# Phase 1 of the decoder: the product with V on TensorE and the row reductions on VectorE are placed at other points of the pipelined step

A Trainium2 kernel in raw Bass, reviewed for correctness before it was run.

## The reference

~~~python
import numpy as np
import jax
import jax.numpy as jnp
def _softmax(x, axis=-1):
    return jax.nn.softmax(x, axis=axis)
def _gelu(x):
    return jax.nn.gelu(x, approximate=True)
def _silu(x):
    return jax.nn.silu(x)
def _sigmoid(x):
    return jax.nn.sigmoid(x)
def _layernorm(x, axis=-1, eps=1e-05):
    m = jnp.mean(x, axis=axis, keepdims=True)
    v = jnp.var(x, axis=axis, keepdims=True)
    return (x - m) / jnp.sqrt(v + eps)
def _scatter_add(tgt, idx, src, axis=0):
    return tgt.at[idx].add(src)
def _segment_sum(src, seg, n):
    return jax.ops.segment_sum(src, seg, n)
kernel_name = 'mk_decoder_preln_d1_seqx_r8_042cc9'
def setup_inputs(seed: int=0):
    np.random.seed(seed)
    _w = jnp.asarray
    def _rec_inputs():
        import jax
        import jax.numpy as jnp
        _rk = jax.random.key(seed)
        x = 7.22e-05 + 1 * jax.random.normal(jax.random.fold_in(_rk, 1), (64, 64, 256), jnp.float32)
        _lenS = 64 - jax.random.randint(jax.random.fold_in(_rk, 7), (64,), 0, max(1, 64 // 4) + 1, jnp.int32)
        _lenS2 = 64 - jax.random.randint(jax.random.fold_in(_rk, 8), (64,), 0, max(1, 64 // 4) + 1, jnp.int32)
        _ctx_2048P = jax.random.normal(jax.random.fold_in(_rk, 11), (64, 16, 256), jnp.float32)
        _ctx_2048c = jax.random.dirichlet(jax.random.fold_in(_rk, 511), 0.3 * jnp.ones((16,), jnp.float32), (64, 64))
        _ctx_2048t = jnp.einsum('bsk,bkd->bsd', _ctx_2048c, _ctx_2048P)
        _ctx_2048t = _ctx_2048t * jax.lax.rsqrt(jnp.mean(jnp.square(_ctx_2048t)) + 1e-12) * 0.953939
        ctx_2048 = 4.13588e-05 + 0.999923 * (_ctx_2048t + 0.3 * jax.random.normal(jax.random.fold_in(_rk, 611), (64, 64, 256), jnp.float32))
        return (x, ctx_2048)
    x, ctx_2048 = _rec_inputs()
    def _L0_attn_setup():
        import jax, jax.numpy as jnp
        import numpy as np
        import math
        HIDDEN = 256
        HEADS = 16
        HEAD_DIM = HIDDEN // HEADS
        SEQ = 256
        BATCH = 1
        THRESH = 0.7
        key = jax.random.key(seed)
        ks = jax.random.split(key, 9)
        init = lambda k, shape: jax.random.normal(k, shape, dtype=jnp.float32) * 0.02
        return {'hidden_states': jax.random.normal(ks[0], (BATCH, SEQ, HIDDEN), dtype=jnp.float32), 'Wq': init(ks[1], (HIDDEN, HIDDEN)), 'bq': jnp.zeros((HIDDEN,), jnp.float32), 'Wk': init(ks[2], (HIDDEN, HIDDEN)), 'bk': jnp.zeros((HIDDEN,), jnp.float32), 'Wv': init(ks[3], (HIDDEN, HIDDEN)), 'bv': jnp.zeros((HIDDEN,), jnp.float32), 'Wo': init(ks[4], (HIDDEN, HIDDEN)), 'bo': jnp.zeros((HIDDEN,), jnp.float32), 'truth_gate': jnp.full((1,), THRESH, jnp.float32), 'balance_gate': jnp.full((1,), THRESH, jnp.float32), 'order_gate': jnp.full((1,), THRESH, jnp.float32), 'justice_gate': jnp.full((1,), THRESH, jnp.float32), 'harmony_gate': jnp.full((1,), THRESH, jnp.float32)}
    _L0_attn_all = _L0_attn_setup()
    _L0_attn_in = {k: v for k, v in _L0_attn_all.items() if k in ('Wq', 'bq', 'Wk', 'bk', 'Wv', 'bv', 'Wo', 'bo', 'truth_gate', 'balance_gate', 'order_gate', 'justice_gate', 'harmony_gate')}
    del _L0_attn_all
    def _L0_xattn_setup():
        import jax, jax.numpy as jnp
        import numpy as np
        N_HEAD = 8
        key = jax.random.key(seed)
        k1, k2, k3 = jax.random.split(key, 3)
        B, D, L = (4, 128, 256)
        q = jax.random.normal(k1, (B, D, L), dtype=jnp.float32)
        k = jax.random.normal(k2, (B, D, L), dtype=jnp.float32)
        v = jax.random.normal(k3, (B, D, L), dtype=jnp.float32)
        gamma = jnp.ones((), dtype=jnp.float32)
        return {'q': q, 'k': k, 'v': v, 'gamma': gamma}
    _L0_xattn_all = _L0_xattn_setup()
    _L0_xattn_in = {k: v for k, v in _L0_xattn_all.items() if k in ('gamma',)}
    del _L0_xattn_all
    def _L0_ffn_setup():
        import jax, jax.numpy as jnp
        import numpy as np
        N_EXPERTS = 8
        TOP_K = 2
        D_MODEL = 256
        D_FF = 128
        BATCH, SEQ = (2, 256)
        def _trunc_normal(key, shape, fan_in):
            std = jnp.sqrt(1.0 / 3.0) / jnp.sqrt(float(fan_in))
            return jax.random.truncated_normal(key, -2.0, 2.0, shape, dtype=jnp.float32) * std
        key = jax.random.key(seed)
        kx, kr, k1, k2, k3 = jax.random.split(key, 5)
        x = jax.random.normal(kx, (BATCH, SEQ, D_MODEL), dtype=jnp.float32)
        router_w = jax.random.uniform(kr, (N_EXPERTS, D_MODEL), dtype=jnp.float32, minval=-1.0, maxval=1.0) / jnp.sqrt(float(D_MODEL))
        w1 = _trunc_normal(k1, (N_EXPERTS, D_MODEL, D_FF), D_MODEL)
        w2 = _trunc_normal(k2, (N_EXPERTS, D_MODEL, D_FF), D_MODEL)
        w3 = _trunc_normal(k3, (N_EXPERTS, D_FF, D_MODEL), D_FF)
        return {'x': x, 'router_w': router_w, 'w1': w1, 'w2': w2, 'w3': w3}
    _L0_ffn_all = _L0_ffn_setup()
    _L0_ffn_in = {k: v for k, v in _L0_ffn_all.items() if k in ('router_w', 'w1', 'w2', 'w3')}
    del _L0_ffn_all
    return {'x': x, 'ctx_2048': ctx_2048, 'L0_attn_Wq': _L0_attn_in['Wq'], 'L0_attn_bq': _L0_attn_in['bq'], 'L0_attn_Wk': _L0_attn_in['Wk'], 'L0_attn_bk': _L0_attn_in['bk'], 'L0_attn_Wv': _L0_attn_in['Wv'], 'L0_attn_bv': _L0_attn_in['bv'], 'L0_attn_Wo': _L0_attn_in['Wo'], 'L0_attn_bo': _L0_attn_in['bo'], 'L0_attn_truth_gate': _L0_attn_in['truth_gate'], 'L0_attn_balance_gate': _L0_attn_in['balance_gate'], 'L0_attn_order_gate': _L0_attn_in['order_gate'], 'L0_attn_justice_gate': _L0_attn_in['justice_gate'], 'L0_attn_harmony_gate': _L0_attn_in['harmony_gate'], 'L0_xattn_gamma': _L0_xattn_in['gamma'], 'L0_ffn_router_w': _L0_ffn_in['router_w'], 'L0_ffn_w1': _L0_ffn_in['w1'], 'L0_ffn_w2': _L0_ffn_in['w2'], 'L0_ffn_w3': _L0_ffn_in['w3']}
def reference(x, ctx_2048, L0_attn_Wq, L0_attn_bq, L0_attn_Wk, L0_attn_bk, L0_attn_Wv, L0_attn_bv, L0_attn_Wo, L0_attn_bo, L0_attn_truth_gate, L0_attn_balance_gate, L0_attn_order_gate, L0_attn_justice_gate, L0_attn_harmony_gate, L0_xattn_gamma, L0_ffn_router_w, L0_ffn_w1, L0_ffn_w2, L0_ffn_w3):
    import jax
    import jax.numpy as jnp
    def _L0_attn_ref(hidden_states, Wq, bq, Wk, bk, Wv, bv, Wo, bo, truth_gate, balance_gate, order_gate, justice_gate, harmony_gate):
        import jax, jax.numpy as jnp
        import numpy as np
        import math
        HIDDEN = 256
        HEADS = 16
        HEAD_DIM = HIDDEN // HEADS
        SEQ = 256
        BATCH = 1
        THRESH = 0.7
        B, S, D = hidden_states.shape
        H, hd = (HEADS, HEAD_DIM)
        def proj(W, b):
            return (hidden_states @ W.T + b).reshape(B, S, H, hd).transpose(0, 2, 1, 3)
        q, k, v = (proj(Wq, bq), proj(Wk, bk), proj(Wv, bv))
        scores = jnp.einsum('bhqd,bhkd->bhqk', q, k) / math.sqrt(hd)
        truth_penalty = jax.nn.sigmoid(truth_gate) * (jnp.linalg.norm(k, axis=-1, keepdims=True) * 0.01)
        logp = jax.nn.log_softmax(scores, axis=-1)
        entropy = -jnp.sum(jnp.exp(logp) * logp, axis=-1, keepdims=True)
        balance_adjustment = jax.nn.sigmoid(balance_gate) * (entropy / math.log(S) * 0.1)
        position_bias = jnp.arange(S, dtype=jnp.float32) / S
        order_bonus = jax.nn.sigmoid(order_gate) * (position_bias * 0.05)
        mean_score = scores.mean(axis=-1, keepdims=True)
        justice_adjustment = jax.nn.sigmoid(justice_gate) * ((mean_score - scores) * 0.1)
        smoothness = -jnp.abs(scores[..., 1:] - scores[..., :-1]).mean(axis=-1, keepdims=True)
        harmony_smooth = jax.nn.sigmoid(harmony_gate) * (smoothness * 0.1)
        scores = scores - truth_penalty + balance_adjustment + order_bonus + justice_adjustment + harmony_smooth
        attn = jax.nn.softmax(scores, axis=-1)
        out = jnp.einsum('bhqk,bhkd->bhqd', attn, v)
        out = out.transpose(0, 2, 1, 3).reshape(B, S, D)
        return out @ Wo.T + bo
    def _L0_xattn_ref(q, k, v, gamma):
        import jax, jax.numpy as jnp
        import numpy as np
        N_HEAD = 8
        B, Dq, Lq = q.shape
        Dv, Lk = (v.shape[-2], v.shape[-1])
        h = N_HEAD
        dq = Dq // h
        dv = Dv // h
        qh = q.reshape(B, h, dq, Lq)
        kh = k.reshape(B, h, dq, Lk)
        vh = v.reshape(B, h, dv, Lk)
        scale = 1.0 / jnp.sqrt(jnp.asarray(dq, dtype=q.dtype))
        qk = jnp.einsum('bhdq,bhdl->bhql', qh, kh) * scale
        sm = jax.nn.softmax(qk, axis=-1)
        ret = jnp.einsum('bhql,bhdl->bhdq', sm, vh)
        ret = ret.reshape(B, Dv, Lq)
        return gamma * ret
    def _L0_ffn_ref(x, router_w, w1, w2, w3):
        import jax, jax.numpy as jnp
        import numpy as np
        N_EXPERTS = 8
        TOP_K = 2
        D_MODEL = 256
        D_FF = 128
        BATCH, SEQ = (2, 256)
        def _trunc_normal(key, shape, fan_in):
            std = jnp.sqrt(1.0 / 3.0) / jnp.sqrt(float(fan_in))
            return jax.random.truncated_normal(key, -2.0, 2.0, shape, dtype=jnp.float32) * std
        B, S, D = x.shape
        xf = x.reshape(-1, D)
        n_tokens = xf.shape[0]
        logits = xf @ router_w.T
        topk_vals, topk_idx = jax.lax.top_k(logits, TOP_K)
        topk_weights = jax.nn.softmax(topk_vals, axis=-1)
        gate = jax.nn.silu(jnp.einsum('nd,edf->enf', xf, w1))
        value = jnp.einsum('nd,edf->enf', xf, w2)
        expert_out = jnp.einsum('enf,efd->end', gate * value, w3)
        tok = jnp.arange(n_tokens)[:, None]
        selected = expert_out[topk_idx, tok]
        out = jnp.sum(selected * topk_weights[..., None], axis=1)
        return out.reshape(B, S, D)
    x = x + _L0_attn_ref(_layernorm(x, axis=-1), L0_attn_Wq, L0_attn_bq, L0_attn_Wk, L0_attn_bk, L0_attn_Wv, L0_attn_bv, L0_attn_Wo, L0_attn_bo, L0_attn_truth_gate, L0_attn_balance_gate, L0_attn_order_gate, L0_attn_justice_gate, L0_attn_harmony_gate)
    x = x + _L0_xattn_ref(_layernorm(x, axis=-1), ctx_2048, ctx_2048, L0_xattn_gamma)
    x = x + _L0_ffn_ref(_layernorm(x, axis=-1), L0_ffn_router_w, L0_ffn_w1, L0_ffn_w2, L0_ffn_w3)
    return x
_drawn_inputs = setup_inputs
def setup_inputs(seed=0):
    import zlib
    import numpy as np
    out = dict(_drawn_inputs(seed))
    spreads = {'L0_attn_bq': (0.0, 0.8),
     'L0_attn_bk': (0.0, 0.8),
     'L0_attn_bv': (0.0, 0.1),
     'L0_attn_bo': (0.0, 0.1)}
    factors = {'L0_attn_Wq': 8.0, 'L0_attn_Wk': 8.0, 'L0_attn_Wv': 3.031}
    for name, (base, spread) in spreads.items():
        noise = np.random.default_rng([zlib.crc32(name.encode()), seed]).standard_normal(out[name].shape)
        drawn = base * np.exp(spread * noise) if base else spread * noise
        out[name] = jnp.asarray(drawn.astype(out[name].dtype))
    for name, factor in factors.items():
        out[name] = (out[name] * factor).astype(out[name].dtype)
    return out
~~~

## The kernel before

This version passed the check below.

Parts that the change does not touch are left out, as marked.

~~~python
import math
from contextlib import ExitStack
import concourse.bass as bass
from concourse import mybir
F32 = mybir.dt.float32
BF16 = mybir.dt.bfloat16
U32 = mybir.dt.uint32
ALU = mybir.AluOpType
ACT = mybir.ActivationFunctionType
AX_X = mybir.AxisListType.X
P = 128
EPS = 1e-5
class Link:
    def __init__(self, eng, sem):
        self.eng, self.sem, self.base, self.n = eng, sem, 0, 0
    def __call__(self, ins):
        ins.then_inc(self.sem, 1)
        self.n += 1
        self.eng.wait_ge(self.sem, self.base + self.n)
    def enter_loop(self):
        self.before = self.n
        self.n = 0
# ... lines 23 to 27 left out
def run_steps(eng, step, first, steady, end, unroll, link=None, per=0):
# ... lines 29 to 35 left out
    with eng.Fori(0, trips) as i:
        if link:
            link.at(i, per)
        for s in range(unroll):
            step(i * unroll + (lo + s), (lo + s) % unroll, True,
                 lambda n, off=0, s=s: i * (unroll // n) + (lo + s + off) // n)
    if link:
# ... lines 43 to 45 left out
def decoder_kernel(nc, t):
    B, S, D = t["x"].shape
    H, HD = 16, D // 16
    TILES = B * S // P
    ctx = ExitStack()
    def sbt(stack, name, shape, dt=F32):
        return stack.enter_context(nc.sbuf_tensor(name, shape, dt))
    def pst(stack, name, shape, dt=F32):
        return stack.enter_context(nc.psum_tensor(name, shape, dt))
    def sem(stack, name):
        return stack.enter_context(nc.semaphore(name))
    x1_dram = nc.dram_tensor("x1_scratch", [B * S, D], F32, kind="Internal").ap()
    x2_dram = nc.dram_tensor("x2_scratch", [B * S, D], F32, kind="Internal").ap()
    qp_dram = nc.dram_tensor("q_parts", [B, 8, 3, 8, D], BF16, kind="Internal").ap()
    o_dram = nc.dram_tensor("o_scratch", [B, 2, P, D], F32, kind="Internal").ap()
    kp_dram = nc.dram_tensor("k_parts", [B, 3, 8, 8, D], BF16, kind="Internal").ap()
# ... lines 62 to 81 left out
def phase1(nc, t, st, sbt, pst, sem, g):
    TILES, D = g["TILES"], g["D"]
# ... lines 84 to 109 left out
    s_sb = sb("s_sb", [P, 16, 64])
    dif = sb("dif", [P, 16, 63])
    dd = sb("dd", [P, 16, 64])
    e1 = sb("e1", [P, 16, 64])
    ed = sb("ed", [P, 16, 64])
    e2 = sb("e2", [P, 8, P])
    pT = sb("pT", [P, 8, P])
    rows = sb("rows", [P, 2, 16, 16])
    KN, ENT, SUM, ABS, MX, Z, RZ, SED, LNZ, KN2, W, T0 = range(12)
    T1, T2, T4 = T0 + 1, T0 + 2, T0 + 4
    att = sb("att", [P, D])
# ... lines 121 to 146 left out
    s_done, s_ready, max_ready, sum_done = sm("s_done"), sm("s_ready"), sm("max_ready"), sm("sum_done")
    dif_ready, d_ready, e1_ready, e2_ready, ed_ready = sm("dif_ready"), sm("d_ready"), sm("e1_ready"), sm("e2_ready"), sm("ed_ready")
    abs_done, z_ready, sed_done = sm("abs_done"), sm("z_ready"), sm("sed_done")
    logs_ready, w_arg, w_ready = sm("logs_ready"), sm("w_arg"), sm("w_ready")
    pT_done, pT_ready, o_done, att_ready = sm("pT_done"), sm("pT_ready"), sm("o_done"), sm("att_ready")
    aT_done, aT_ready, y_done, x1_ready = sm("aT_done"), sm("aT_ready"), sm("y_done"), sm("x1_ready")
    qp_ready = sm("qp_ready")
    rz_ready, xb_ready, pool_own = sm("rz_ready"), sm("xb_ready"), sm("pool_own")
    c_copied, c_rest, cp_ready = [sm(f"c_copied{i}") for i in range(2)], sm("c_rest_ready"), sm("cp_ready")
    x1_stored = [sm(f"x1_stored{i}") for i in range(2)]
    qp_stored = [sm(f"qp_stored{i}") for i in range(2)]
    cp_stored = [sm(f"cp_stored{i}") for i in range(4)]
    N_STEADY = (3, TILES - 5)
# ... lines 160 to 163 left out
    def _(sp):
# ... lines 165 to 172 left out
        for tile, name in ((bq, "bq"), (bk, "bk")):
            sp.dma_start(tile[:], t[name].rearrange("(c p) -> p c", p=P), allow_slow_non_contiguous=True).then_inc(small_in, 16)
        for tile, name in ((bv, "bv"), (bo, "bo")):
            a = t[name]
# ... lines 177 to 221 left out
    def _(pe):
# ... lines 223 to 251 left out
            for n in range(8):
                last = nc.tensor.transpose(ps_s[:, n // 4, (n % 4) * P:(n % 4 + 1) * P], e2[:, n, :], ident[:])
            last.then_inc(pT_done, 1)
        def transpose_att(u):
            pe.wait_ge(att_ready, u + 1)
            for kc in range(2):
                last = nc.tensor.transpose(ps_o[:, kc * P:(kc + 1) * P], att[:, kc * P:(kc + 1) * P], ident[:])
            last.then_inc(aT_done, 1)
        def project_out(u):
            pe.wait_ge(aT_ready, u + 1)
            for kc in range(2):
                last = nc.tensor.matmul(ps_o[:, 0:D], aT[:, kc, :], wo[:, kc, :], start=kc == 0, stop=kc == 1)
            last.then_inc(y_done, 1)
        def scores(u, s2, steady):
            pe.wait_ge(qk_ready, u + 1)
            if steady or u >= 1:
                pe.wait_ge(pT_ready, u)
            for m in range(2):
                for j in range(4):
                    for b in range(2):
                        last = nc.tensor.matmul(ps_s[64 * b:64 * b + 64, j, m * P:(m + 1) * P],
                                                qT[32 * j:32 * j + 32, s2, m, 64 * b:64 * b + 64],
                                                kT[32 * j:32 * j + 32, s2, m, b, :, :], start=True, stop=True)
            last.then_inc(s_done, 1)
        def norms(u, s2, steady):
            if steady or u + 1 < TILES:
                pe.wait_ge(hT_ready, u + 2)
            if steady or u >= 1:
                pe.wait_ge(kn_read, u)
            for m in range(2):
                last = nc.tensor.matmul(ps_x[:, 256 + 8 * m:264 + 8 * m], ksq[:, s2, m, :], cst[:, 2:10],
                                        start=True, stop=True)
            last.then_inc(kn_done, 1)
        def times_v(u, s2, steady):
            pe.wait_ge(v_ready, u + 1)
            pe.wait_ge(pT_ready, u + 1)
            if steady or u >= 1:
                pe.wait_ge(x1_ready, u)
            for n in range(8):
                for b in range(2):
                    last = nc.tensor.matmul(ps_o[64 * b:64 * b + 64, n * 34:(n + 1) * 34],
                                            pT[:, n, 64 * b:64 * b + 64], vblk[:, s2, b, n, :, :],
                                            start=True, stop=True)
            last.then_inc(o_done, 1)
        def step(u, s, steady, over):
            here, ahead, behind = (steady or 0 <= u < TILES), (steady or -1 <= u < TILES - 1), (steady or 1 <= u <= TILES)
            s2, n2 = s % 2, (s + 1) % 2
            if ahead:
                project_qk(u + 1, n2, steady)
            if here:
                weights(u)
            if ahead:
                project_v(u + 1, n2, steady)
            if behind:
                transpose_att(u - 1)
            if steady or u + 2 < TILES:
                transpose_x(u + 2, s2, steady)
            if behind:
                project_out(u - 1)
            if ahead:
                scores(u + 1, n2, steady)
                norms(u + 1, n2, steady)
            if here:
                times_v(u, s2, steady)
        pe.wait_ge(small_in, 12 * 16)
        pe.wait_ge(weights_in, 4 * 16)
        run_steps(pe, step, -2, N_STEADY, TILES + 1, 4)
    @block.scalar
    def _(act):
        link = Link(act, act_own)
        act.preload_act_table_set("natural_log_exp_and_others")
        act.wait_ge(small_in, 12 * 16)
        nc.scalar.activation(sig[:], gates[:], ACT.Exp, scale=-1.0).then_inc(sig_done, 1)
        act.wait_ge(setup_done, 1)
        nc.scalar.activation(coef[:, 5:6], coef[:, 5:6], ACT.Exp).then_inc(sig_done, 1)
        act.wait_ge(sig_done, 2)
        def evacuate_qk(m, n2):
            nc.scalar.activation(qT[:, n2, m, :], ps_qk[:, m, :], ACT.Identity, bias=bq[:, m:m + 1])
            for par in range(2):
                nc.scalar.activation(kT[:, n2, m, :, par, :], ps_qk[:, 2 + m, :].rearrange("p (b k) -> p b k", b=2),
                                     ACT.Identity, bias=bkm[:, m, par:par + 1], scale=cst[:, par:par + 1])
            return nc.scalar.activation(ksq[:, n2, m, :], ps_qk[:, 2 + m, :], ACT.Square, bias=bk[:, m:m + 1])
        def rsqrt(v, ready, u, done):
            act.wait_ge(ready, u + 1)
            link(nc.scalar.activation(v[:, 1:2], v[:, 0:1], ACT.Ln))
            nc.scalar.activation(v[:, 2:3], v[:, 1:2], ACT.Exp, scale=-0.5).then_inc(done, 1)
        def step(u, s, steady, over):
            s2, n2 = s % 2, (s + 1) % 2
            here, ahead, behind = (steady or 0 <= u < TILES), (steady or -1 <= u < TILES - 1), (steady or 1 <= u <= TILES)
            if here:
                act.wait_ge(s_done, u + 1)
                if steady or u >= 1:
                    act.wait_ge(dif_ready, u)
                    act.wait_ge(d_ready, u)
                    act.wait_ge(sum_done, u)
                nc.scalar.activation(s_sb[:].rearrange("p (j h) k -> p j (h k)", j=4), ps_s[:, :, 0:256], ACT.Copy,
                                     scale=1.0 / math.sqrt(16)).then_inc(s_ready, 1)
            if steady or 2 <= u <= TILES + 1:
                rsqrt(ln2[:, s2, :], var2_ready, u - 2, rs2_ready)
            if behind:
                act.wait_ge(c_rest, u)
                nc.scalar.activation(cp[:, (s - 1) % 4, 1, :], cr[:], ACT.Copy).then_inc(c_copied[1], 1)
            if here:
                act.wait_ge(c_loaded[s], over(4) * 16 + 16)
                if steady or u >= 4:
                    act.wait_ge(cp_stored[s], over(4) * 96)
                nc.scalar.activation(cp[:, s, 0, :], c[:, s, :], ACT.Copy).then_inc(c_copied[0], 1)
            if ahead:
                act.wait_ge(qk_done, u + 2)
                if steady or u >= 1:
                    act.wait_ge(kn_done, u)
                evacuate_qk(0, n2)
            if here:
                act.wait_ge(d_ready, u + 1)
                if steady or u >= 1:
                    act.wait_ge(pT_done, u)
                    act.wait_ge(ed_ready, u)
                    act.wait_ge(z_ready, u)
                nc.scalar.activation(e2[:].rearrange("p n k -> p (n k)"), dd[:].rearrange("p h k -> p (h k)"), ACT.Exp,
                                     scale=coef[:, 4:5]).then_inc(e2_ready, 1)
                nc.scalar.activation(e1[:], dd[:], ACT.Exp).then_inc(e1_ready, 1)
            if steady or u + 2 < TILES:
                rsqrt(ln_s[:, s2, :], var1_ready, u + 2, rs1_ready)
            if behind:
                act.wait_ge(w_arg, u)
                nc.scalar.activation(rows[:, n2, W, :], rows[:, n2, T4, :], ACT.Exp).then_inc(w_ready, 1)
            if here:
                act.wait_ge(pT_done, u + 1)
                if steady or u >= 1:
                    act.wait_ge(o_done, u)
                nc.scalar.activation(pT[:], ps_s[:, 0:2, :].rearrange("p a (n k) -> p (a n) k", k=P), ACT.Copy,
                                     scale=coef[:, 5:6]).then_inc(pT_ready, 1)
            if behind:
                act.wait_ge(aT_done, u)
                if steady or u >= 2:
                    act.wait_ge(y_done, u - 1)
                nc.scalar.activation(aT[:], ps_o[:, 0:256].rearrange("p (c t) -> p c t", c=2), ACT.Copy).then_inc(aT_ready, 1)
            if ahead:
                evacuate_qk(1, n2).then_inc(qk_ready, 1)
            if steady or u + 2 < TILES:
                act.wait_ge(xT_done, u + 3)
# ... lines 393 to 398 left out
            if here:
                act.wait_ge(z_ready, u + 1)
                link(nc.scalar.activation(rows[:, s2, LNZ, :], rows[:, s2, Z, :], ACT.Ln))
                act.wait_ge(kn_read, u + 1)
                link(nc.scalar.activation(rows[:, s2, KN, :], rows[:, s2, KN2, :], ACT.Ln))
                nc.scalar.activation(rows[:, s2, KN, :], rows[:, s2, KN, :], ACT.Exp, scale=0.5).then_inc(logs_ready, 1)
        run_steps(act, step, -2, N_STEADY, TILES + 2, 4, link, 4 * 4)
    @block.gpsimd
    def _(pool):
        link = Link(pool, pool_own)
        tt = nc.gpsimd.tensor_tensor
        def step(u, s, steady, over):
            s2, s4 = s % 2, s % 4
            here, behind = (steady or 0 <= u < TILES), (steady or 1 <= u <= TILES)
            R = rows[:, s2]
            if here:
                pool.wait_ge(s_ready, u + 1)
                pool.wait_ge(max_ready, u + 1)
                if steady or u >= 1:
                    pool.wait_ge(e1_ready, u)
                tt(dd[:], s_sb[:], bc(R[:, MX, :], 64), ALU.subtract).then_inc(d_ready, 1)
            if behind:
                Rb = rows[:, (s - 1) % 2]
                pool.wait_ge(rz_ready, u)
                pool.wait_ge(sed_done, u)
                pool.wait_ge(logs_ready, u)
                link(tt(Rb[:, ENT, :], Rb[:, RZ, :], Rb[:, SED, :], ALU.mult))
                link(tt(Rb[:, ENT, :], Rb[:, LNZ, :], Rb[:, ENT, :], ALU.subtract))
                link(tt(Rb[:, T0:T0 + 5, :], Rb[:, 0:5, :], cf[:], ALU.mult))
                link(tt(Rb[:, T0:T2, :], Rb[:, T0:T2, :], Rb[:, T2:T4, :], ALU.add))
                link(tt(Rb[:, T0, :], Rb[:, T0, :], Rb[:, T1, :], ALU.add))
                link(tt(Rb[:, T1, :], Rb[:, T4, :], Rb[:, T0, :], ALU.add))
                link(tt(Rb[:, T0, :], Rb[:, T0, :], Rb[:, T1, :], ALU.subtract))
                tt(Rb[:, T4, :], Rb[:, T0, :], Rb[:, T4, :], ALU.add).then_inc(w_arg, 1)
            if here:
                if steady or u >= 1:
                    pool.wait_ge(abs_done, u)
                tt(dif[:], s_sb[:, :, 1:64], s_sb[:, :, 0:63], ALU.subtract).then_inc(dif_ready, 1)
                pool.wait_ge(e1_ready, u + 1)
                pool.wait_ge(d_ready, u + 1)
                if steady or u >= 1:
                    pool.wait_ge(sed_done, u)
                tt(ed[:], e1[:], dd[:], ALU.mult).then_inc(ed_ready, 1)
            if behind:
                pool.wait_ge(c_copied[1], u)
                pool.wait_ge(c_rest, u)
                tt(cp[:, (s - 1) % 4, 2, :], cr[:], cp[:, (s - 1) % 4, 1, :], ALU.subtract).then_inc(cp_ready, 1)
            if here:
                pool.wait_ge(c_copied[0], u + 1)
                if steady or u >= 1:
                    pool.wait_ge(cp_ready, u)
                tt(cr[:], c[:, s, :], cp[:, s, 0, :], ALU.subtract).then_inc(c_rest, 1)
                pool.wait_ge(xhat_ready, u + 1)
                tt(x[:, s4, :], x[:, s4, :], bo[:], ALU.add).then_inc(xb_ready, 1)
        pool.wait_ge(small_in, 12 * 16)
        pool.wait_ge(setup_done, 1)
        run_steps(pool, step, 0, (4, TILES - 4), TILES + 1, 4, link, 4 * 7)
    @block.vector
    def _(dve):
        link = Link(dve, dve_own)
        link(nc.vector.memset(vblk[:], 0.0))
        nc.vector.memset(vblk[0:64, :, :, :, 0, 16:17], 1.0).then_inc(zeros_done, 1)
        nc.vector.memset(vblk[64:128, :, :, :, 1, 16:17], 1.0).then_inc(zeros_done, 1)
        dve.wait_ge(zeros_done, 2)
        dve.wait_ge(small_in, 12 * 16)
        link(nc.vector.tensor_copy(ident16[:], ident[:]))
        dve.wait_ge(sig_done, 1)
        link(nc.vector.tensor_scalar(sig[:], sig[:], 1.0, None, ALU.add))
        link(nc.vector.reciprocal(sig[:], sig[:]))
        for i, (gate, f) in enumerate(((0, -0.01), (1, 0.1 / math.log(64)), (3, 0.1 / 64), (4, -0.1 / 63))):
            link(nc.vector.tensor_scalar(coef[:, i:i + 1], sig[:, gate:gate + 1], f, None, ALU.mult))
        link(nc.vector.tensor_scalar(coef[:, 4:5], sig[:, 3:4], -0.1, 1.0, ALU.mult, ALU.add))
        for i in range(5):
            link(nc.vector.tensor_copy(cf[:, i, :], coef[:, i:i + 1].to_broadcast([P, 16])))
        link(nc.vector.tensor_scalar(coef[:, 5:6], cst[:, 10:11], sig[:, 2:3], 0.05, ALU.mult, ALU.mult))
        for par in range(2):
            link(nc.vector.tensor_scalar(bkm[:, :, par], bk[:], cst[:, par:par + 1], None, ALU.mult))
        nc.vector.tensor_scalar(bkm[:, :, 0], bk[:], cst[:, 0:1], None, ALU.mult).then_inc(setup_done, 1)
        dve.wait_ge(setup_done, 1)
        def ln_stats(src, stt, v, ready):
            link(nc.vector.bn_stats(stt[:, 0:6], src))
            dve.sem_inc(waits_met, 1)
            link(nc.vector.bn_aggr(stt[:, 6:8], stt[:, 0:6]))
            nc.vector.tensor_scalar(v[:, 0:1], stt[:, 7:8], EPS, None, ALU.add).then_inc(ready, 1)
        def ln_apply(dst, src, stt, v):
            link(nc.vector.scalar_tensor_tensor(out=v[:, 3:4], in0=v[:, 2:3], scalar=v[:, 2:3], in1=v[:, 0:1],
                                                op0=ALU.mult, op1=ALU.mult))
            link(nc.vector.tensor_scalar(v[:, 3:4], v[:, 3:4], -0.5, 1.5, ALU.mult, ALU.add))
            link(nc.vector.tensor_tensor(v[:, 3:4], v[:, 3:4], v[:, 2:3], ALU.mult))
            return nc.vector.tensor_scalar(dst, src, stt[:, 6:7], v[:, 3:4], ALU.subtract, ALU.mult)
        def step(u, s, steady, over):
            s2, n2 = s % 2, (s + 1) % 2
            here, ahead, behind = (steady or 0 <= u < TILES), (steady or -1 <= u < TILES - 1), (steady or 1 <= u <= TILES)
            ahead2 = steady or u + 2 < TILES
            R = rows[:, s2]
            if here:
                dve.wait_ge(s_ready, u + 1)
                nc.vector.tensor_reduce(R[:, MX, :], s_sb[:], AX_X, ALU.max).then_inc(max_ready, 1)
                nc.vector.tensor_reduce(R[:, SUM, :], s_sb[:], AX_X, ALU.add).then_inc(sum_done, 1)
                dve.wait_ge(kn_done, u + 1)
                if steady or u >= 2:
                    dve.wait_ge(logs_ready, u - 1)
                nc.vector.tensor_scalar(R[:, KN2, :].rearrange("p (j m r) -> p m j r", j=4, m=2),
                                        ps_x[:, 256:272].rearrange("p (m j r) -> p m j r", m=2, j=4), 1e-18, None,
                                        ALU.max).then_inc(kn_read, 1)
            if ahead2:
                s4 = (s + 2) % 4
                dve.wait_ge(x_loaded[s4], over(4, 2) * 16 + 16)
                if steady or u >= 0:
                    dve.wait_ge(rs1_ready, u + 1)
                ln_stats(x[:, s4, :], stats[:, s2, :], ln_s[:, s2, :], var1_ready)
            if here:
                dve.wait_ge(v_done, u + 1)
                if steady or u >= 2:
                    dve.wait_ge(o_done, u - 1)
                for par in range(2):
                    rr = slice(64 * par, 64 * par + 64)
                    for b in range(2):
                        o = vblk[rr, s2, b, :, par, 0:16].rearrange("p (j m) e -> p m j e", m=2)
                        i0 = ps_v[rr, b, :].rearrange("p (m j r e) -> p m j r e", m=2, j=4, r=2)[:, :, :, par]
                        i1 = bv[rr, :].rearrange("p (m j r e) -> p m j r e", m=2, j=4, r=2)[:, :, :, par]
                        ins = nc.vector.tensor_tensor(o, i0, i1, ALU.add)
                        if (par, b) != (1, 1):
                            link(ins)
                ins.then_inc(v_ready, 1)
            if ahead2:
                dve.wait_ge(rs1_ready, u + 3)
                dve.wait_ge(var1_ready, u + 3)
                if steady or u >= 0:
                    dve.wait_ge(xT_done, u + 1)
                ln_apply(xhat[:, s2, :], x[:, s4, :], stats[:, s2, :], ln_s[:, s2, :]).then_inc(xhat_ready, 1)
            if behind:
                dve.wait_ge(o_done, u)
                dve.wait_ge(w_ready, u)
                Rb = rows[:, n2]
                o = ps_o[:, 0:272].rearrange("p (h e) -> p h e", e=17)
                link(nc.vector.tensor_tensor(recw[:, 0, :], o[:, :, 16], Rb[:, W, :], ALU.mult))
                link(nc.vector.reciprocal(recw[:, 1, :], recw[:, 0, :]))
                link(nc.vector.tensor_tensor(recw[:, 1, :], recw[:, 1, :], Rb[:, W, :], ALU.mult))
                for m in range(2):
                    om = o.rearrange("p (j m r) e -> p m j r e", j=4, m=2)[:, m, :, :, 0:16]
                    rm = recw[:, 1, :].rearrange("p (j m r) -> p m j r", j=4, m=2)[:, m].unsqueeze(3).to_broadcast([P, 4, 2, 16])
                    am = att[:, m * P:(m + 1) * P].rearrange("p (j r e) -> p j r e", j=4, r=2)
                    ins = nc.vector.tensor_tensor(am, om, rm, ALU.mult)
                    if m == 0:
                        link(ins)
                ins.then_inc(att_ready, 1)
            if steady or 2 <= u <= TILES + 1:
                dve.wait_ge(rs2_ready, u - 1)
                dve.wait_ge(var2_ready, u - 1)
                link(ln_apply(q[:], x1[:, s2, :], stats2[:, s2, :], ln2[:, s2, :]))
                if steady or u >= 4:
                    dve.wait_ge(qp_stored[s2], over(2, -2) * 96)
                link(nc.vector.tensor_copy(qp[:, s2, 0, :], q[:]))
                link(nc.vector.tensor_tensor(r[:], q[:], qp[:, s2, 0, :], ALU.subtract))
                link(nc.vector.tensor_copy(qp[:, s2, 1, :], r[:]))
                nc.vector.tensor_tensor(qp[:, s2, 2, :], r[:], qp[:, s2, 1, :], ALU.subtract).then_inc(qp_ready, 1)
            if here:
                dve.wait_ge(e1_ready, u + 1)
                nc.vector.tensor_reduce(R[:, Z, :], e1[:], AX_X, ALU.add).then_inc(z_ready, 1)
                dve.wait_ge(z_ready, u + 1)
                nc.vector.reciprocal(R[:, RZ, :], R[:, Z, :]).then_inc(rz_ready, 1)
            if here:
                dve.wait_ge(dif_ready, u + 1)
                nc.vector.tensor_reduce(R[:, ABS, :], dif[:], AX_X, ALU.add, apply_absolute_value=True).then_inc(abs_done, 1)
            if behind:
                sx = (s - 1) % 4
                dve.wait_ge(y_done, u)
                dve.wait_ge(xb_ready, u)
                if steady or u >= 3:
                    dve.wait_ge(x1_stored[n2], over(2, -1) * 16)
                link(nc.vector.tensor_tensor(x1[:, n2, :], ps_o[:, 0:D], x[:, sx, :], ALU.add))
                nc.vector.bn_stats(stats2[:, n2, 0:6], x1[:, n2, :]).then_inc(x1_ready, 1)
                dve.wait_ge(x1_ready, u)
                dve.sem_inc(waits_met, 1)
                link(nc.vector.bn_aggr(stats2[:, n2, 6:8], stats2[:, n2, 0:6]))
                nc.vector.tensor_scalar(ln2[:, n2, 0:1], stats2[:, n2, 7:8], EPS, None, ALU.add).then_inc(var2_ready, 1)
            if here:
                dve.wait_ge(ed_ready, u + 1)
                nc.vector.tensor_reduce(R[:, SED, :], ed[:], AX_X, ALU.add).then_inc(sed_done, 1)
        PER = 4 + 2 + 3 + 3 + 2 + 4 + 3
        run_steps(dve, step, -2, N_STEADY, TILES + 2, 4, link, 4 * PER)
def phase2(nc, t, st, sbt, pst, sem, g):
    B, S, D = g["B"], g["S"], g["D"]
    HX = 8
    ident16, gamma = g["ident16"], g["gamma"]
    x1_dram, x2_dram, qp_dram, kp_dram, o_dram = (g[k] for k in ("x1_dram", "x2_dram", "qp_dram", "kp_dram", "o_dram"))
    SCALE = 1.0 / math.sqrt(S // HX)
    PAIRS = B // 2
    def sb(name, shape, dt=F32):
        return sbt(st, name, shape, dt)
    def sm(name):
        return sem(st, name)
    ks = sb("ks", [P, 4, HX, D], BF16)
    qs = sb("qs", [P, 4, HX, D], BF16)
    vT = sb("vT", [P, 4, 2, 64])
    vaug = sb("vaug", [P, 4, 2, HX, 32])
    mx = sb("mx", [P, 2, 16])
    mp = sb("mp", [P, 2, 48], BF16)
    mr = sb("mr", [P, 2, 16])
    mT = sb("mT", [48, 2, P], BF16)
    pr = sb("pr", [P, 2, 4, 2, D])
    o_sb = sb("o_sb", [P, 2, 2, D])
    num = sb("num", [P, 2, D])
    den = sb("den", [P, 2, D])
    r0 = sb("r0", [P, D])
    ra = sb("ra", [P, D])
    lnd = sb("lnd", [P, D])
    ones, twos, minus, gammas = sb("ones", [P, D]), sb("twos", [P, D]), sb("minus", [P, 16]), sb("gammas", [P, D])
    x1 = sb("x1_in", [P, 2, D])
    x2 = sb("x2_tile", [P, 2, D])
    ps_s = pst(st, "ps2_s", [P, 2, 2, D])
    ps_t = pst(st, "ps2_t", [P, 2, 2, 2, D])
    ps_o = pst(st, "ps2_o", [P, 2, D])
    ps_m = pst(st, "ps2_m", [P, P * 4], BF16)
    zero_done, ones_done = sm("zero_done"), sm("ones_done")
    act_own, pool_own, r0_ready = sm("act2_own"), sm("pool2_own"), sm("r0_ready")
    dve_own = sm("dve2_own")
    waits_met, sp_waits_met = sm("waits2_met"), sm("sp_waits_met")
    kq_loaded = [sm(f"kq_loaded{i}") for i in range(4)]
    v_loaded = [sm(f"v_loaded{i}") for i in range(2)]
    m_loaded = [sm(f"m_loaded{i}") for i in range(4)]
    x1_loaded = [sm(f"x1_loaded{i}") for i in range(2)]
    o_moved = [sm(f"o_moved{i}") for i in range(4)]
    o_stored = [sm(f"o_stored{i}") for i in range(2)]
    x2_stored = [sm(f"x2_stored{i}") for i in range(2)]
    s_ready, max_done, mp_ready, mT_done, mT_ready = sm("s2_ready"), sm("max2_done"), sm("mp_ready"), sm("mT_done"), sm("mT_ready")
    st_ready, exp_done, pv_done, o_ready = sm("st_ready"), sm("exp_done"), sm("pv_done"), sm("o_ready")
    vaug_ready, x2_ready = sm("vaug_ready"), sm("x2_ready")
    STEADY = (7, B - 5)
# ... lines 629 to 687 left out
    def _(pe):
# ... lines 689 to 700 left out
        def step(b, s, steady, over):
# ... lines 702 to 707 left out
            for p in range(4):
                if here:
# ... lines 710 to 712 left out
                    for h in (2 * p, 2 * p + 1):
                        for lc in range(2):
                            last = nc.tensor.matmul(ps_t[:, p % 2, h % 2, lc, :], ks[:, s, h, lc * P:(lc + 1) * P],
                                                    qs[:, s, h, :], start=True, stop=True)
                    last.then_inc(st_ready, 1)
                if ahead:
                    for h in (2 * p, 2 * p + 1):
# ... lines 720 to 722 left out
                        for c in range(2):
                            last = nc.tensor.matmul(ps_s[:, h % 2, c, :], qs[0:96, sa, h, c * P:(c + 1) * P],
                                                    ks[0:96, sa, h, :], start=True, stop=True)
                        last.then_inc(s_ready, 1)
                if p == 0 and (steady or 1 <= b <= B):
# ... lines 728 to 778 left out
    def _(pool):
# ... lines 780 to 788 left out
        def step(b, s, steady, over):
# ... lines 790 to 796 left out
            if s % 2 == 1 and (steady or 3 <= b < B + 2):
# ... lines 798 to 805 left out
                if steady or b >= 7:
                    pool.wait_ge(x2_stored[p], over(4, -3) * 16)
                tt(x2[:, p, :], ra[:], x1[:, p, :], ALU.add).then_inc(x2_ready, 1)
                pool.wait_ge(x2_ready, over(2, -1))
        run_steps(pool, step, -2, STEADY, B + 2, 4, link, 2 * 5)
    @block.vector
    def _(dve):
# ... lines 813 to 817 left out
        def step(b, s, steady, over):
            if steady or b + 2 < B:
                n = (s + 2) % 2
                for h in range(HX):
                    dve.wait_ge(s_ready, 8 * (b + 2) + h + 1)
                    nc.vector.tensor_reduce(mx[:, n, 2 * h:2 * h + 2], ps_s[:, h % 2, :, :], AX_X, ALU.max).then_inc(max_done, 1)
                dve.wait_ge(max_done, 8 * (b + 2) + 8)
                if steady or b >= 0:
# ... lines 826 to 833 left out
def phase3(nc, t, st, sbt, pst, sem, g):
    D = g["D"]
    E, TOK, BL = 8, 512, 4
    T = g["B"] * g["S"] // TOK
# ... lines 838 to 873 left out
    STEADY = (1, T - 1)
    block = st.enter_context(nc.Block())
    @block.sync
    def _(sp):
        def rows(ap, k):
            return ap[bass.ds(k * TOK, TOK), :].rearrange("(n p) d -> p n d", p=P)
        def step(k, s, steady, over):
            if steady or k + 1 < T:
                n = (s + 1) % 2
                if steady or k >= 1:
                    sp.wait_ge(acc_done, 8 * (k - 1) + 1)
                sp.dma_start(x[:, n, :, :], rows(x2_dram, k + 1)).then_inc(x_loaded[n], 16)
            if steady or k >= 1:
                sp.wait_ge(acc_done, 8 * k)
                sp.dma_start(rows(out, k - 1), acc[:, (s - 1) % 2, :, :]).then_inc(stored[(s - 1) % 2], 16)
        run_steps(sp, step, -1, STEADY, T + 1, 2)
        for i in range(2):
            sp.wait_ge(stored[i], 16 * (T // 2))
    @block.tensor
    def _(pe):
# ... lines 894 to 908 left out
        def expert_out(k, e, steady):
# ... lines 910 to 913 left out
            for bl in range(BL):
                last = nc.tensor.matmul(ps_y[:, bl, :], hh[:, e % 2, bl * P:(bl + 1) * P], w3[:, e, :],
                                        start=True, stop=True)
            last.then_inc(y_done, 1)
        def step(k, s, steady, over):
# ... lines 919 to 942 left out
    def _(act):
        link = Link(act, act_own)
        def step(k, s, steady, over):
            here, ahead = (steady or 0 <= k < T), (steady or k + 1 < T)
            n2 = (s + 1) % 2
            for e in range(E):
                if here:
# ... lines 950 to 959 left out
                if ahead and e == 4:
                    for kc in range(2):
                        act.wait_ge(xT_done, 2 * (k + 1) + kc + 1)
                        if kc == 0 and (steady or k >= 1):
                            act.wait_ge(gv_done, 8 * k)
                        nc.scalar.activation(xnT[:, n2, kc, :], ps_x[:], ACT.Copy).then_inc(xT_ready, 1)
                if ahead and e == 6:
                    act.wait_ge(dl_ready, k + 2)
# ... lines 968 to 971 left out
    def _(dve):
        link = Link(dve, own)
        def add_expert(k, s, e, steady):
# ... lines 975 to 982 left out
            for bl in range(BL):
                before = x[:, s, bl, :] if e == 0 else acc[:, s, bl, :]
                ins = nc.vector.scalar_tensor_tensor(out=acc[:, s, bl, :], in0=ps_y[:, bl, :],
                                                     scalar=wt[:, s, bl, e:e + 1], in1=before,
                                                     op0=ALU.mult, op1=ALU.add)
                if bl < BL - 1:
                    link(ins)
            ins.then_inc(acc_done, 1)
        def step(k, s, steady, over):
            here, ahead = (steady or 0 <= k < T), (steady or k + 1 < T)
            n2 = (s + 1) % 2
            for e in range(E):
                if here:
# ... lines 996 to 1005 left out
                if ahead and e == 1:
                    dve.wait_ge(x_loaded[n2], ((k + 1) // 2 + 1) * 16 if not steady else (k + 1 - n2) * 8 + 16)
                    for n in range(BL):
                        link(nc.vector.bn_stats(stats[:, n, :], x[:, n2, n, :]))
                    for n in range(BL):
                        dve.sem_inc(waits_met, 1)
                        link(nc.vector.bn_aggr(mv[:, n, :], stats[:, n, :]))
                    nc.vector.tensor_scalar(v3[:, 0, :], mv[:, :, 1], EPS, None, ALU.add).then_inc(var_ready, 1)
                if ahead and e == 3:
                    dve.wait_ge(rs_ready, k + 2)
                    dve.wait_ge(var_ready, k + 2)
                    link(nc.vector.tensor_tensor(v3[:, 3, :], v3[:, 2, :], v3[:, 2, :], ALU.mult))
                    link(nc.vector.tensor_tensor(v3[:, 3, :], v3[:, 3, :], v3[:, 0, :], ALU.mult))
                    link(nc.vector.tensor_scalar(v3[:, 3, :], v3[:, 3, :], -0.5, 1.5, ALU.mult, ALU.add))
                    link(nc.vector.tensor_tensor(v3[:, 3, :], v3[:, 3, :], v3[:, 2, :], ALU.mult))
                    if steady or k >= 0:
                        dve.wait_ge(xT_done, 2 * k + 2)
                    for n in range(BL):
                        ins = nc.vector.tensor_scalar(xn[:, n, :], x[:, n2, n, :], mv[:, n, 0:1], v3[:, 3, n:n + 1],
                                                      ALU.subtract, ALU.mult)
                        if n < BL - 1:
# ... lines 1027 to 1039 left out
                if ahead and e == 7:
                    dve.wait_ge(tw_ready, 2 * (k + 2))
                    for n in range(BL):
                        for j, dst in ((0, wt[:, n2, n, :]), (1, wtb[:, n, :])):
                            link(nc.vector.tensor_scalar(dst, iota8[:], idf[:, n, j:j + 1], dl[:, 1 + j, n:n + 1],
                                                         ALU.is_equal, ALU.mult))
                    nc.vector.tensor_tensor(wt[:, n2, :, :], wt[:, n2, :, :], wtb[:], ALU.add).then_inc(wt_ready, 1)
        dve.wait_ge(ffn_in, 5 * 16)
        run_steps(dve, step, -1, STEADY, T + 1, 2, link, 2 * (8 * 4 + 8 + 4 + 3 + 1 + 8 + 1 + 8))
def kernel(**inputs):
# ... lines 1050 to 1053 left out
    B, S, D = a["x"].shape
# ... lines 1055 to 1061 left out
    arrays = {
# ... lines 1063 to 1070 left out
        "iota8": np.tile(np.arange(8, dtype=np.float32), (P, 1)),
# ... lines 1072 to 1074 left out
    for name, v in arrays.items():
        v = np.ascontiguousarray(v)
        feeds["in_" + name] = v
        t[name] = nc.dram_tensor("in_" + name, v.shape, mybir.dt.from_np(v.dtype), kind="ExternalInput").ap()
    t["out"] = nc.dram_tensor("out_x", (B, S, D), F32, kind="ExternalOutput").ap()
# ... lines 1080 to 1083 left out
~~~

## The change

The change loosens the software pipeline of phase 1 so that engines wait less on each other inside a step. TensorE issues `times_v` for the previous tile after the next tile's Q/K projection. VectorE takes the row maximum first, then the previous tile's `ABS` and `SED` sums, and leaves `Z` and its reciprocal to the end of the step. The arithmetic, buffers and semaphores stay the same.

~~~diff
--- before.py
+++ after.py
@@ -297,8 +297,10 @@
             here, ahead, behind = (steady or 0 <= u < TILES), (steady or -1 <= u < TILES - 1), (steady or 1 <= u <= TILES)
             s2, n2 = s % 2, (s + 1) % 2
             if ahead:
                 project_qk(u + 1, n2, steady)
+            if behind:
+                times_v(u - 1, n2, steady)
             if here:
                 weights(u)
             if ahead:
                 project_v(u + 1, n2, steady)
@@ -310,10 +312,8 @@
                 project_out(u - 1)
             if ahead:
                 scores(u + 1, n2, steady)
                 norms(u + 1, n2, steady)
-            if here:
-                times_v(u, s2, steady)
         pe.wait_ge(small_in, 12 * 16)
         pe.wait_ge(weights_in, 4 * 16)
         run_steps(pe, step, -2, N_STEADY, TILES + 1, 4)
     @block.scalar
@@ -493,8 +493,15 @@
             R = rows[:, s2]
             if here:
                 dve.wait_ge(s_ready, u + 1)
                 nc.vector.tensor_reduce(R[:, MX, :], s_sb[:], AX_X, ALU.max).then_inc(max_ready, 1)
+            if behind:
+                dve.wait_ge(dif_ready, u)
+                nc.vector.tensor_reduce(rows[:, n2, ABS, :], dif[:], AX_X, ALU.add, apply_absolute_value=True)\
+                    .then_inc(abs_done, 1)
+                dve.wait_ge(ed_ready, u)
+                nc.vector.tensor_reduce(rows[:, n2, SED, :], ed[:], AX_X, ALU.add).then_inc(sed_done, 1)
+            if here:
                 nc.vector.tensor_reduce(R[:, SUM, :], s_sb[:], AX_X, ALU.add).then_inc(sum_done, 1)
                 dve.wait_ge(kn_done, u + 1)
                 if steady or u >= 2:
                     dve.wait_ge(logs_ready, u - 1)
@@ -552,16 +559,8 @@
                 link(nc.vector.tensor_copy(qp[:, s2, 0, :], q[:]))
                 link(nc.vector.tensor_tensor(r[:], q[:], qp[:, s2, 0, :], ALU.subtract))
                 link(nc.vector.tensor_copy(qp[:, s2, 1, :], r[:]))
                 nc.vector.tensor_tensor(qp[:, s2, 2, :], r[:], qp[:, s2, 1, :], ALU.subtract).then_inc(qp_ready, 1)
-            if here:
-                dve.wait_ge(e1_ready, u + 1)
-                nc.vector.tensor_reduce(R[:, Z, :], e1[:], AX_X, ALU.add).then_inc(z_ready, 1)
-                dve.wait_ge(z_ready, u + 1)
-                nc.vector.reciprocal(R[:, RZ, :], R[:, Z, :]).then_inc(rz_ready, 1)
-            if here:
-                dve.wait_ge(dif_ready, u + 1)
-                nc.vector.tensor_reduce(R[:, ABS, :], dif[:], AX_X, ALU.add, apply_absolute_value=True).then_inc(abs_done, 1)
             if behind:
                 sx = (s - 1) % 4
                 dve.wait_ge(y_done, u)
                 dve.wait_ge(xb_ready, u)
@@ -573,10 +572,12 @@
                 dve.sem_inc(waits_met, 1)
                 link(nc.vector.bn_aggr(stats2[:, n2, 6:8], stats2[:, n2, 0:6]))
                 nc.vector.tensor_scalar(ln2[:, n2, 0:1], stats2[:, n2, 7:8], EPS, None, ALU.add).then_inc(var2_ready, 1)
             if here:
-                dve.wait_ge(ed_ready, u + 1)
-                nc.vector.tensor_reduce(R[:, SED, :], ed[:], AX_X, ALU.add).then_inc(sed_done, 1)
+                dve.wait_ge(e1_ready, u + 1)
+                nc.vector.tensor_reduce(R[:, Z, :], e1[:], AX_X, ALU.add).then_inc(z_ready, 1)
+                dve.wait_ge(z_ready, u + 1)
+                nc.vector.reciprocal(R[:, RZ, :], R[:, Z, :]).then_inc(rz_ready, 1)
         PER = 4 + 2 + 3 + 3 + 2 + 4 + 3
         run_steps(dve, step, -2, N_STEADY, TILES + 2, 4, link, 4 * PER)
 def phase2(nc, t, st, sbt, pst, sem, g):
     B, S, D = g["B"], g["S"], g["D"]
~~~

## The check

The check is the build for the chip, then a run in the instruction-level simulator with its race detector on. The run must end, and the outputs must be finite and agree with the reference within bounds. The ways it can end:

A. it passes
B. a data race: two accesses to the same memory (SBUF, PSUM or DRAM) that nothing orders, a PSUM bank conflict among them
C. a semaphore race: a wait that different increments can meet, or an increment or clear that is not ordered with a wait and can change what the wait sees
D. deadlock or hang: instructions wait on each other for ever, whether the build finds the cycle, the simulator stops, or the run times out
E. NaN or inf turns up in an output or on the way
F. wrong values: finite, but they differ from the reference by more than the check allows
G. a read of memory that was never written or still holds another tile's data, or an access out of bounds
H. the build refuses the kernel: no space, an operand or instruction that the hardware rules do not allow, or a check of the builder such as low-precision accumulation
I. the chip stops the program with an error

## The review, before the run

With `TILES` = 32, a step is written as u below.

**Counts and indices.** `times_v(u - 1, n2, steady)` runs for u = 1..32, so 32 `o_done` increments remain. `n2` is the parity of u-1, so `vblk[:, s2, ...]` is the right slot. `ABS` and `SED` go to `rows[:, n2, ...]` for u = 1..32, which VectorE reaches because its steps end at `TILES + 2`. No `link` call moved, and a steady VectorE step still has 2+3+3+4+7+2 = 21, equal to `PER`.

**Deadlock.** In step u, `max(u)` needs only `s_ready`. `SED(u-1)` needs `ed_ready, u` from Pool step u-1. Pool's log block needs `sed_done, u` from VectorE step u, after a max that does not depend on that block. `times_v(u-1)` needs `pT_ready, u`, `v_ready, u` and `x1_ready, u-1`, all from step u-1. ScalarE's `pT(u)` needs `o_done, u`, and TensorE issues that product before `weights(u)`. `Z(u)` comes last on VectorE, and ScalarE asks for it only at `LNZ`. No cycle is found.

**PSUM.** `ps_o` still passes in turn through `o_done`, `att_ready`, `aT_done`, `aT_ready`, `y_done` and `x1_ready`. `project_qk(u+1)` now precedes `times_v(u-1)`, but `scores(u)` has already waited for `qk_ready, u+1` and `norms(u)` for `hT_ready, u+2`. The `KN2` read of `ps_x` still precedes `xhat_ready`, and `transpose_x`, whose waits are not shown, must have that before reading `xhat`.

**SBUF across engines.**
- `pT` is rewritten after `o_done, u`.
- `vblk` is rewritten after `o_done, u-1`.
- `s_sb` is rewritten after `dif_ready`, `d_ready` and `sum_done`.
- `dif` is rewritten after `abs_done`, and `ed` after `sed_done`.
- `e1` is rewritten after `ed_ready` and `z_ready`.
- Pool reads `ABS` under `sed_done`, which VectorE issues after `ABS`, as before.
- Row slots of tile u-2 are free, because Pool's `dif(u-1)` follows its log block.

**Pool against itself on `dd`, the least trusted place.** `dd` has one buffer. Pool reads it in `tt(ed[:], e1[:], dd[:], ALU.mult)` and rewrites it in the next step with `tt(dd[:], s_sb[:], ...)`. The waits before the rewrite are `s_ready, u+1`, `max_ready, u+1` and `e1_ready, u`. None of them names `ed_ready`.

Formerly `SED(u-1)` stood at the end of VectorE step u-1, behind `dve.wait_ge(ed_ready, u)`. `max(u)` followed it, so `max_ready, u+1` carried the completion of `ed(u-1)` back to Pool. Now `max(u)` runs before that wait, and the edge is gone.

For u >= 2 a side path remains. After `ed(u-1)` Pool issues `cp[..., 2, :]` and waits for `cp_ready, u-1`, which covers `ed(u-1)` if completion in program order is credited.

For u = 1 that path is absent, since step 0 has no `behind` block and the `cp_ready` wait starts at u = 1. `s_ready, 2` carries `dif_ready, 1` and `d_ready, 1`, both from Pool instructions before `ed(0)`. `e1_ready, 1` comes from an input of `ed(0)`. `max_ready, 2` follows `Z(0)`, which waits only for `e1_ready, 1`. Nothing orders the read by `ed(0)` before the write by `dd(1)` except Pool's issue order.

Whether the detector accepts issue order here decides the result. On silicon each Q7 core keeps its own 16 partitions in order, so the values should survive. The Trainium skill's GPSIMD page says, however, that consecutive Pool instructions are no barrier between cores. The code itself waits on Pool's own completion for this kind of reuse: `pool.wait_ge(cp_ready, u)` before `cr` is rewritten, and `pool.wait_ge(x2_ready, ...)` after `ra` is read in phase 2. That suggests a write after an unfinished read on the same engine is reported.

**Numerics and build.** Operands, shapes and dtypes are unchanged.

Chances: A 0.37, B 0.51, C 0.02, D 0.05, E 0.01, F 0.02, G 0.01, H 0.01, I 0.00.

Forecast: B

## The result

The version failed with a data race.

~~~text
RaceCondition: Single-core race (core 0)
WRITE(dd) without proper synchronization with prior op READ(dd) which is Pool instruction #8, but this WRITE is only synchronized with Pool instructions through #7.
Prior Instruction I-2194 :  PL TensorTensor wait:S[d_ready]>=1 out=[dt.float32@ed_set:[[1024, 128], [1, 1024]]] in=[dt.float32@e1_set:[[1024, 128], [1, 1024]], dt.float32@dd_set:[[1024, 128], [1, 1024]]] op=AluOpType.mult  update:S[ed_ready]++1
Current Instruction I-2202 :  PL TensorTensor wait:S[e1_ready]>=1 out=[dt.float32@dd_set:[[1024, 128], [1, 1024]]] in=[dt.float32@s_sb_set:[[1024, 128], [1, 1024]], dt.float32@rows_set+320:[[512, 128], [1, 16], [0, 64]]] op=AluOpType.subtract  update:S[d_ready]++1
~~~

## The repair

A later version passed the same check. Against the failing version:

~~~diff
--- before.py
+++ after.py
@@ -410,18 +410,19 @@
         def step(u, s, steady, over):
             s2, s4 = s % 2, s % 4
             here, behind = (steady or 0 <= u < TILES), (steady or 1 <= u <= TILES)
             R = rows[:, s2]
             if here:
                 pool.wait_ge(s_ready, u + 1)
                 pool.wait_ge(max_ready, u + 1)
                 if steady or u >= 1:
                     pool.wait_ge(e1_ready, u)
+                    pool.wait_ge(ed_ready, u)
                 tt(dd[:], s_sb[:], bc(R[:, MX, :], 64), ALU.subtract).then_inc(d_ready, 1)
             if behind:
                 Rb = rows[:, (s - 1) % 2]
                 pool.wait_ge(rz_ready, u)
                 pool.wait_ge(sed_done, u)
                 pool.wait_ge(logs_ready, u)
                 link(tt(Rb[:, ENT, :], Rb[:, RZ, :], Rb[:, SED, :], ALU.mult))
                 link(tt(Rb[:, ENT, :], Rb[:, LNZ, :], Rb[:, ENT, :], ALU.subtract))
                 link(tt(Rb[:, T0:T0 + 5, :], Rb[:, 0:5, :], cf[:], ALU.mult))
~~~

## Why

The report concerns two Pool instructions on `dd`, which has one buffer. The reader is `tt(ed[:], e1[:], dd[:], ALU.mult)`, and the later writer is `tt(dd[:], s_sb[:], bc(R[:, MX, :], 64), ALU.subtract)`.

The trips can be counted from the printed waits. The prior instruction waits for `S[d_ready]>=1`. The code writes `pool.wait_ge(d_ready, u + 1)` there, so u = 0. The current instruction waits for `S[e1_ready]>=1`, which comes from `pool.wait_ge(e1_ready, u)`, so u = 1. The operand `rows_set+320` agrees: slot 1 begins at 16·16 = 256, and `MX` is row 4, which adds 4·16 = 64. The pair is therefore `ed` of tile 0 and `dd` of tile 1.

Before the change an ordering edge ran through VectorE. Its step u-1 ended with `dve.wait_ge(ed_ready, u)` and the `SED` reduction, and the maximum of step u came after that. Pool's `pool.wait_ge(max_ready, u + 1)` therefore implied that `ed` of tile u-1 had completed. Nothing in the Pool code says so; the protection depended on where VectorE did its work.

The change moves the `SED` block, with its `ed_ready` wait, to a point after the maximum of the next step. For u = 1 the three waits in front of the `dd` write then cover the following:

- `s_ready` at 2: ScalarE had waited for `dif_ready`, `d_ready` and `sum_done` at 1. The first two come from Pool instructions issued before `ed` of tile 0.
- `max_ready` at 2: VectorE had waited for that `s_ready` and, in step 0, for `e1_ready` at 1 before `Z`. None of these needs `ed`.
- `e1_ready` at 1: this signals an input of `ed`, not its completion.

ScalarE does wait for `ed_ready, u`, but only after `act.wait_ge(d_ready, u + 1)`, hence after the write in question. So the known Pool progress stops short of the reader. The tool says this as "only synchronized with Pool instructions through #7", with the read at #8.

The repair adds `pool.wait_ge(ed_ready, u)` inside the `steady or u >= 1` branch, before the write. `ed_ready` is incremented once per tile, by `ed` alone, so the value u means that tile u-1 has finished reading `dd`. This is a real completion wait, so it cures the missing order and does not merely silence the report. It cannot deadlock by itself, because that `ed` is earlier in Pool's own code. The changed schedule stays, and the repaired version passed.

The move of `times_v` on TensorE has nothing to do with the fault. Neither have the later places of `ABS`, `Z` and `RZ`, since none of them carried the `ed_ready` wait.

The runs do not show whether later tiles were also unordered. From u = 2 on, `pool.wait_ge(cp_ready, u)` in the preceding Pool step, where its value is u-1, waits for an instruction issued after `ed` of tile u-1. The wording "through #7" suggests that this would be credited, and in that case only the first pair lacked order. Putting `SED` back at the end of the step would restore the old edge as well (not run).

## On a chip

Probably only the checker objects, though no chip run is shown. By the Trainium skill's page "GPSIMD Engine Reference", each Q7 core serves its own 16 partitions and starts the next instruction once its share of the last is done, and both instructions touch `dd` in the same partition layout. The measured hazard on that page is a core reading partitions that a different core wrote, which does not occur here.

## The review in hindsight

The review was right in the letter, the buffer, the instruction pair and the trip. The deciding step was to list the waits in front of the `dd` rewrite, note that "None of them names `ed_ready`", and then ask which wait had carried that order before: `max_ready`, by way of `SED` at the end of the VectorE step. It also found the side path through `cp_ready` for u >= 2 and saw that it is absent for u = 1, where the report landed.

What it left open was whether the detector accepts issue order on one engine. It judged this from the code's own habit of waiting on Pool's completion before reusing `cr` and `ra`, and the report confirmed that reading. No real flaw is found; 0.37 on a pass reflects that open question.

## What to carry to other kernels

When a reduction or another consumer is moved across a signal on its engine, write down which waits stood before that signal, because every engine that waits on the signal inherited them. For each single-buffered tile, check that the waits before the rewrite cover the completion of each reader, even when reader and writer are on the same engine. Check the first trips separately, since side paths under conditions such as `u >= 1` may not exist there yet.
